# A change to a kernel

A Trainium2 kernel in raw Bass. Each change is traced through the code before it is run; then its result is given, and at the end why.

## The inputs

The reference program's inputs, by name, type and shape:

~~~text
x: float32 [8, 192, 48, 48]
L0_conv_in_proj_w: float32 [768, 192]
L0_conv_conv_w: float32 [384, 1, 3, 3]
L0_conv_conv_b: float32 [384]
L0_conv_x_proj_w: float32 [4, 44, 384]
L0_conv_dt_w: float32 [4, 384, 12]
L0_conv_dt_b: float32 [4, 384]
L0_conv_A_logs: float32 [1536, 16]
L0_conv_Ds: float32 [1536]
L0_conv_ln_w: float32 [384]
L0_conv_ln_b: float32 [384]
L0_conv_out_proj_w: float32 [192, 384]
L1_conv_w_qkv: float32 [576, 192]
L1_conv_b_qkv: float32 [576]
L1_conv_w_dw: float32 [576, 1, 3, 3]
L1_conv_b_dw: float32 [576]
L1_conv_w_proj: float32 [192, 192]
L1_conv_b_proj: float32 [192]
L1_conv_temperature: float32 [4, 1, 1]
~~~

## The kernel

This version passes the check below. Parts that the changes do not touch are left out, as marked.

~~~python
from contextlib import ExitStack
import numpy as np
import concourse.bass as bass
from concourse import mybir
F32 = mybir.dt.float32
BF16 = mybir.dt.bfloat16
ALU = mybir.AluOpType
ACT = mybir.ActivationFunctionType
ds = bass.ds
NB, C, H, W = 8, 192, 48, 48
L = H * W
CP = 96
CT = C // CP
DI = 384
J = DI // 128
K, N, R = 4, 16, 12
CH = 8 * W
NC = L // CH
HP = H + 2
PAD = HP * HP
JC = J * CH
HEADS, HD = 4, 48
PAIRS = HEADS // 2
MT = L // 128
QC = 2 * CH
QT = 6
GN_OPS = 21
LN65536 = 16.0 * float(np.log(2.0))
U = 0
DTS = U + 2 * J * L
DT0 = (64, 0, 96, 32)
ROWS = 4
ROWB = DTS + L
ROWC = ROWB + 2 * ROWS * CH
Y = ROWC + 2 * ROWS * CH
XS = Y + J * L
NH = 4
DEL, DU, HC, DBU, HB = (XS + i * JC for i in (0, 2, 4, 6, 10))
SCAN_END = HB + NH * JC
STG = Y
POOL_N = (1, 4, 6, 9, 12, 14)
DVE_N = tuple(i for i in range(N) if i not in POOL_N)
NP, ND = len(POOL_N), len(DVE_N)
Z = J * L
SQ = 0
XN0 = Y + J * L
PADS = PAD + 4
V = 0
XP2 = V + PAIRS * L
XN1 = XP2 + 3 * PADS
AREA = SCAN_END
X = AREA - CT * L
VT = X - MT * PAIRS * 128
KZ = VT - HEADS * L
Q = KZ - PAIRS * L
PB = Q - 4 * QC
XPAD = J * L
XF = XPAD + PADS + 8
WCUR = XF + CT * L
KS = XN1 + CT * L
# ... lines 61 to 63 left out
def build(nc, t, out):
    ctx = ExitStack()
    with ctx:
        def sb(name, shape, dt=F32):
            return ctx.enter_context(nc.sbuf_tensor(name, shape, dt))
        def sem(name):
            return ctx.enter_context(nc.semaphore(name))
# ... lines 71 to 76 left out
        d_sum = sb("d_sum", [128, J, 2])
# ... lines 78 to 91 left out
        b_pr = sb("b_pr", [CP, CT])
        t_q = sb("t_q", [128, PAIRS])
        t_all = sb("t_all", [128, HEADS])
        t_neg = sb("t_neg", [128, HEADS])
        hones = sb("hones", [128, 128])
        hind = sb("hind", [128, 2])
        ssel = sb("ssel", [128, 2])
        eps5 = sb("eps5", [128, 1])
        ntiny = sb("ntiny", [128, 1])
        stiny = sb("stiny", [128, 1])
        ones = sb("ones", [128, 1])
        ln_shift = sb("ln_shift", [128, 1])
        zeros = sb("zeros", [128, J])
        rows = nc.dram_tensor("bc_rows", (2, 4 * N, L), F32, kind="Internal").ap()
        hst = sb("hst", [128, N, J])
        gst = sb("gst", [CP, CT, 6, 6])
        gmv = sb("gmv", [CP, CT, 2])
        gdm = sb("gdm", [CP, CT])
        gd2 = sb("gd2", [CP, CT])
        gq = sb("gq", [CP, CT])
        gmean = sb("gmean", [CP, CT])
        glog = sb("glog", [CP, CT])
        grs = sb("grs", [CP, 2, CT])
        gnb = sb("gnb", [CP, 2, CT])
        area = sb("area", [128, AREA])
        ps = ctx.enter_context(nc.psum_tensor("ps", [128, 8, 512], F32))
        def ar(off, n, p0=0, p1=128):
            return area[p0:p1, off:off + n]
# ... lines 120 to 128 left out
        hb = ar(HB, NH * JC).rearrange("p (b j l) -> p b j l", b=NH, j=J)
# ... lines 130 to 150 left out
        consts = sem("consts")
        prepared = sem("prepared")
# ... lines 153 to 175 left out
        scan = sem("scan")
        dbus = sem("dbus")
        carry = sem("carry")
# ... lines 179 to 231 left out
        def alone(e):
            e.sem_inc(passed, 1)
        def barrier(e, b, i):
            alone(e)
            e.drain().then_inc(phase, 1)
            e.wait_ge(phase, b * 16 + 4 * (i + 1))
        def wait_stored(e, b):
            e.wait_ge(stored, b * 16 + 16)
        def wait_conv(e, b, j):
            e.wait_ge(conv, b * 54 + (18 * j + 18))
        def wait_cv2(e, b, i):
            e.wait_ge(cv2, b * 108 + (18 * i + 18))
        def snap(e, v):
            return v if isinstance(v, int) else e.snap(v)
        def conv_taps(e, base, i, done, src, dst, w, bias):
            base = snap(e, base + 18 * i)
            acc = dst.rearrange("p (h w) -> p h w", h=H)
            for tap in range(9):
                dy, dx = divmod(tap, 3)
                for half in range(2):
                    r = H // 2 * half
                    a, x = acc[:, r:r + H // 2], src[:, r + dy:r + dy + H // 2, dx:dx + W]
                    if tap == 0:
                        e.tensor_scalar(a, x, w[:, i, 0:1], bias[:, i:i + 1], ALU.mult, ALU.add).then_inc(done, 1)
                    else:
                        e.wait_ge(done, base + (2 * tap - 1 + half))
                        e.scalar_tensor_tensor(out=a, in0=x, scalar=w[:, i, tap:tap + 1], in1=a,
                                               op0=ALU.mult, op1=ALU.add).then_inc(done, 1)
        def conv_qkv(e, b, i):
            p, kind = divmod(i, 3)
            e.wait_ge(qk_ev, b * 36 + (6 * i + 6 + 2))
            conv_taps(e, b * 108, i, cv2, xp2[i % 3], (v_v[:, p], q_v[:, p], kz[:, 2 * p])[kind], w_dw, b_dw)
        def copy_vt(e, b, p, g):
            n = (min(4 * g + 4, MT) - 4 * g) * 128
            e.wait_ge(vt_mm, b * 10 + (5 * p + g + 1))
            e.activation(vt[:, p, 4 * g:min(4 * g + 4, MT)],
                         ps[:, 3 + g % 2, 0:n].rearrange("p (m c) -> p m c", c=128), ACT.Copy).then_inc(vt_ev, 1)
        def column_copy(e, b, j):
            wait_conv(e, b, J - 1)
            e.wait_ge(gel, b * 3 + (j + 1))
            return u_v[:, 1, j].rearrange("p (w h) -> p w h", w=W), u_v[:, 0, j].rearrange("p (h w) -> p w h", h=H)
        def walk(e, body):
            for k in range(K):
                last, nxt = ((k - 1, NC - 1) if k else None), ((k + 1, 0) if k < K - 1 else None)
                body(k, 0, 0, last, (k, 1))
                with e.Fori(0, 2) as cc:
                    c = e.snap(2 * cc)
                    body(k, c + 1, 1, (k, c), (k, c + 2))
                    body(k, c + 2, 0, (k, c + 1), (k, c + 3))
                body(k, NC - 1, 1, (k, NC - 2), nxt)
        def pos(k, c):
            return c * CH if k < 2 else (NC - 1) * CH - c * CH
        def rev(ap, k):
            return ap if k < 2 else ap[:, ::-1]
        ps3 = ps[:, 2:5, 0:CH]
        def y_chunk(k, c):
            if k % 2 == 0:
                return y_v[:, :, ds(pos(k, c), CH)]
            return y_v.rearrange("p j (h w) -> p j w h", h=H)[:, :, ds(c * 8 if k < 2 else (NC - 1) * 8 - c * 8, 8), :]
        def y_psum(k):
            p = ps[:, 5:8, 0:CH]
            return p if k % 2 == 0 else p.rearrange("p j (w h) -> p j w h", w=8)
        @block.sync
        def _(e):
            for dst, src in loads:
                e.dma_start(dst, src).then_inc(consts, 16)
            e.dma_start(xf, t["x"][0:1].rearrange("o (t p) l -> p (o t) l", p=CP)).then_inc(x_in, 16)
            def row_group(g, k, c, q, first, dst, landed):
                alone(e)
                e.dma_start(dst[:, q % 2], rows[k % 2:k % 2 + 1, 2 * N * (k // 2) + first + ROWS * q:
                                               2 * N * (k // 2) + first + ROWS * (q + 1), ds(pos(k, c), CH)]
                            .broadcast_to([128, ROWS, CH])).then_inc(landed[q % 2], 16)
            def b_group(g, k, c, q):
                e.wait_ge(dbus, g * 16 + (ROWS * q + ROWS))
                row_group(g, k, c, q, 0, row_b, b_in)
            def c_group(g, k, c, q):
                before = ROWS * ((q + 2) % 4) + ROWS
                e.wait_ge(hcp, g * NP + (NP * (q // 2) + sum(n < before for n in POOL_N)))
                alone(e)
                e.wait_ge(c_ps, g * ND + (ND * (q // 2) + sum(n < before for n in DVE_N)))
                row_group(g, k, c, q, N, row_c, c_in)
            def scan_rows(b):
                for o in range(2):
                    e.wait_ge(xp_dv, b * 12 + (6 * o + 8))
                    alone(e)
                    e.dma_start(rows[o], stage[:, o]).then_inc(rows_out[o], 16)
                e.wait_ge(rows_out[0], b * 16 + 16)
                alone(e)
                e.wait_ge(phase, b * 16 + 4)
                alone(e)
                b_group(e.snap(b * 24), 0, 0, 0)
                def body(k, c, par, last, nxt):
                    g = e.snap(b * 24 + (c + k * NC))
                    for q in range(4):
                        if q < 3:
                            b_group(g, k, c, q + 1)
                        elif nxt:
                            if nxt[0] != k and nxt[0] == 1:
                                e.wait_ge(rows_out[1], b * 16 + 16)
                                alone(e)
                            b_group(g + 1, *nxt, 0)
                        c_group(g, k, c, q)
                walk(e, body)
            def image(b, nxt):
                scan_rows(b)
                e.wait_ge(phase, b * 16 + 8)
                e.dma_start(x_v, t["x"][ds(b, 1)].rearrange("o (t p) l -> p (o t) l", p=CP)).then_inc(x_in, 16)
                wait_cv2(e, b, QT - 1)
                e.dma_start(xf, t["x"][ds(nxt, 1)].rearrange("o (t p) l -> p (o t) l", p=CP)).then_inc(x_in, 16)
                e.wait_ge(x2s, b * 12 + 16)
                e.dma_start(out[ds(b, 1)].rearrange("o (t p) l -> p (o t) l", p=CP), x_v).then_inc(stored, 16)
            with e.Fori(0, NB - 1) as b:
                image(b, b + 1)
                alone(e)
            image(NB - 1, NB - 1)
            e.wait_ge(stored, (NB + 1) * 16)
        @block.tensor
        def _(e):
            e.wait_ge(consts, 16 * len(loads))
            e.wait_ge(prepared, 13)
            def group_sum(b, q, step):
                e.wait_ge(gn_v, (b * 2 + q) * GN_OPS + (14 + 4 * step))
                e.matmul(ps[0:CP, 5, 8 * step:8 * step + CT], gmat[:], (gq[:], gmv[:, :, 0])[step == 0],
                         start=True, stop=True).then_inc(gn_p, 1)
            def in_proj_tile(n):
                e.wait_ge(w_st, n + 1)
                for q in range(3):
                    for s in range(2):
                        for k in range(CT):
                            m = e.matmul(ps[:, 2 * q + s, 0:CH], w_cur[:, k], xf[:, k, (2 * q + s) * CH:(2 * q + s + 1) * CH],
                                         start=k == 0, stop=k == CT - 1)
                    m.then_inc(in_mm, 1)
# ... lines 364 to 370 left out
            def front(b):
                for o in range(2):
                    e.wait_ge(gel if o == 0 else uwh, b * 3 + 3)
                    alone(e)
                    with e.Fori(0, 3) as cc:
                        for s in range(2):
                            e.wait_ge(xp_ev, b * 12 + cc * 2 + (6 * o + s + 1))
                            e.wait_ge(xp_dv, b * 12 + cc * 2 + (6 * o + s + 1))
                            for j in range(J):
                                m = e.matmul(ps[:, 2 * o + s, 0:CH], w_xp[:, j, o],
                                             u_v[:, o, j, ds(cc * 2 * CH + s * CH, CH)], start=j == 0, stop=j == J - 1)
                            m.then_inc(xp_mm, 1)
            def scan_phase(b):
                def delta_tile(k, c, j, bank=0):
                    e.matmul(ps[:, bank, 0:CH], w_dt[:, k, j * 128:(j + 1) * 128], dts[:, ds(pos(k, c), CH)],
                             start=True, stop=True).then_inc(dp_mm, 1)
                for j in range(J):
                    delta_tile(0, 0, j, 2 + j)
                def body(k, c, par, last, nxt):
                    g = e.snap(b * 24 + (c + k * NC))
                    g16, g3 = e.snap(g * 16), e.snap(g * 3)
                    gp, gd = e.snap(g * NP), e.snap(g * ND)
                    for i in range(N):
                        if i in POOL_N:
                            e.wait_ge(hcp, gp + (NP + POOL_N.index(i) + 1))
                            prod = hb[:, i % NH]
                        else:
                            e.wait_ge(hcs, gd + (1 + DVE_N.index(i) + 1))
                            prod = hc[:, DVE_N.index(i) % 2]
                        if i == 0:
                            e.wait_ge(yev, g + 1)
                        for j in range(J):
                            m = e.matmul(ps[:, 5 + j, 0:CH], ident[:], prod[:, j], start=i == 0, stop=i == N - 1)
                        m.then_inc(ysum, 1)
                        if nxt and i in (0, 2, 4):
                            e.wait_ge(dp_rd, g3 + (3 + i // 2))
                            delta_tile(*nxt, i // 2)
                        if i in (8, 10, 12):
                            j = (i - 8) // 2
                            if k == 0:
                                e.matmul(ps[:, 5 + j, 0:CH], d_diag[:, j], u_v[:, 0, j, ds(pos(k, c), CH)],
                                         start=False, stop=False)
                            else:
                                e.matmul(y_psum(k)[:, j], ident[:], y_chunk(k, c)[:, j], start=False, stop=False)
                walk(e, body)
            def back(b):
                alone(e)
                with e.Fori(0, 3) as cc:
                    for s in range(2):
                        e.wait_ge(cen, b * 6 + cc * 2 + (s + 1))
                        for j in range(J):
                            m = e.matmul(ps[:, 6 + s, 0:CH], mean_m[:], y_v[:, j, ds(cc * 2 * CH + s * CH, CH)],
                                         start=j == 0, stop=j == J - 1)
                        m.then_inc(mu_mm, 1)
                with e.Fori(0, 3) as cc:
                    for s in range(2):
                        e.wait_ge(sqs, b * 6 + cc * 2 + (s + 1))
                        e.wait_ge(nrm, b * 18 + cc * 6 + (3 * s + 3))
                        for j in range(J):
                            m = e.matmul(ps[:, s, 0:CH], mean_m[:], sq_v[:, j, ds(cc * 2 * CH + s * CH, CH)],
                                         start=j == 0, stop=j == J - 1)
                        m.then_inc(var_mm, 1)
                e.wait_ge(xnz, b * 2 + 2)
                e.wait_ge(cen, b * 6 + 8)
                alone(e)
                with e.Fori(0, 3) as cc:
                    for s in range(2):
                        for j in range(J):
                            e.wait_ge(z_ge, b * 18 + cc * 6 + (3 * s + j + 1))
                            for k in range(CT):
                                m = e.matmul(ps[:, 2 + 3 * s + j, 0:CH], w_in[:, k, DI + j * 128:DI + (j + 1) * 128],
                                             xn0[:, k, ds(cc * 2 * CH + s * CH, CH)], start=k == 0, stop=k == CT - 1)
                            m.then_inc(z_mm, 1)
                e.wait_ge(z_ge, b * 18 + 24)
                alone(e)
                with e.Fori(0, 3) as cc:
                    for s in range(2):
                        e.wait_ge(gate, b * 18 + cc * 6 + (3 * s + 3))
                        for h in range(CT):
                            e.wait_ge(x1s, b * 12 + cc * 4 + (2 * s + h + 1))
                            for j in range(J):
                                m = e.matmul(ps[0:CP, 2 * s + h, 0:CH], w_out[:, j, h * CP:(h + 1) * CP],
                                             y_v[:, j, ds(cc * 2 * CH + s * CH, CH)], start=j == 0, stop=j == J - 1)
                            m.then_inc(o_mm, 1)
# ... lines 455 to 459 left out
                def qkv(i):
                    with e.Fori(0, 3) as cc:
                        for s in range(2):
                            e.wait_ge(qk_ev, b * 36 + cc * 2 + (6 * i + s + 1))
                            for k in range(CT):
                                m = e.matmul(ps[:, 6 + s, 0:CH], w_qkv[:, k, i * 128:(i + 1) * 128],
                                             xn1[:, k, ds(cc * 2 * CH + s * CH, CH)], start=k == 0, stop=k == CT - 1)
                            m.then_inc(qk_mm, 1)
                def transpose_v(p, g):
                    if g >= 2:
                        e.wait_ge(vt_ev, b * 10 + (5 * p + g - 1))
                    for m in range(4 * g, min(4 * g + 4, MT)):
                        i = e.matmul(ps[:, 3 + g % 2, (m % 4) * 128:(m % 4) * 128 + 128],
                                     v_v[:, p, m * 128:(m + 1) * 128], ident[:], start=True, stop=True)
                    i.then_inc(vt_mm, 1)
                def q_norm(p, c):
                    if c == 0:
                        e.wait_ge(qsq, b * 4 + 2 * p + 1)
                    if c >= 2:
                        e.wait_ge(n_ac, b * 36 + (18 * p + 3 * c - 3))
                    e.matmul(ps[:, c % 2, 0:CH], hones[:], sqq[p][:, c * CH:(c + 1) * CH],
                             start=True, stop=True).then_inc(n_mm, 1)
                def k_norms(p):
                    e.wait_ge(qsq, b * 4 + 2 * p + 2)
                    for m in range(MT):
                        i = e.matmul(ps[:, 2, 2 * m:2 * m + 2], sqk[p][:, m * 128:(m + 1) * 128], hind[:],
                                     start=True, stop=True)
                    i.then_inc(n_mm, 1)
                def row_sums(p):
                    e.wait_ge(o_ev, b * 6 + (3 * p + 3 + 1))
                    for m in range(MT):
                        i = e.matmul(ps[:, 6 - 5 * p, 2 * m:2 * m + 2], q_v[:, p, m * 128:(m + 1) * 128], ssel[:],
                                     start=True, stop=True)
                    i.then_inc(r_mm, 1)
                def spread_inverses(p):
                    e.wait_ge(r_v, b * 4 + (2 * p + 2))
                    for g in range(5):
                        q = 5 * p + g
                        if g >= 2:
                            e.wait_ge(on, b * 10 + (q - 1))
                        for m in range(4 * g, min(4 * g + 4, MT)):
                            i = e.matmul(ps[:, 6 - 4 * p + g % 2, (m % 4) * 128:(m % 4) * 128 + 128],
                                         spread[:, p, m], ident[:], start=True, stop=True)
                        i.then_inc(r_mm, 1)
# ... lines 504 to 541 left out
                        def scores(w):
                            m, h = divmod(w, 2)
                            e.wait_ge(ex, base + (w + 1))
                            if p == 1 and w < 3:
                                e.wait_ge(in_ev, b * 9 + c * 3 + (3 * J + 1 + w))
                            for s in range(2):
                                i = e.matmul(ps[:, 2 * (w % 3) + s, 0:CH], kz[:, 2 * p + h, m * 128:(m + 1) * 128],
                                             q_v[:, p, ds(c * QC + s * CH, CH)], start=True, stop=True)
                            i.then_inc(s_mm, 1)
                        def values(w):
                            m, h = divmod(w, 2)
                            e.wait_ge(ex, base + (w + 4))
                            if w == 0:
                                e.wait_ge(o_ev, turn + 1)
                            for s in range(2):
                                i = e.matmul(ps[64 * h:64 * h + 64, 6 + s, 0:CH], vt[:, p, m, 64 * h:64 * h + 64],
                                             pb[:, w % 4, s * CH:(s + 1) * CH], start=m == 0, stop=m == MT - 1)
                            i.then_inc(pv, 1)
# ... lines 560 to 583 left out
                        wait_stored(e, b)
                        alone(e)
                    f(b)
                    barrier(e, b, i)
        @block.vector
        def _(e):
            e.memset(ones[:], 1.0).then_inc(prepared, 1)
            e.memset(eps5[:], 1e-5).then_inc(prepared, 1)
            e.memset(ntiny[:], -1e-24).then_inc(prepared, 1)
            e.memset(stiny[:], 65536e-24).then_inc(prepared, 1)
            e.memset(ln_shift[:], 0.5 * LN65536).then_inc(prepared, 1)
            e.wait_ge(consts, 16 * len(loads))
            e.memset(zeros[:], 0.0).then_inc(prepared, 1)
            e.scalar_tensor_tensor(out=t_neg[:], in0=t_all[:], scalar=-1.0, in1=t_all[:],
                                   op0=ALU.mult, op1=ALU.min).then_inc(prepared, 1)
            e.tensor_tensor(d_sum[:], d_skip[:, :, 0:2], d_skip[:, :, 2:4], ALU.add).then_inc(prepared, 1)
            e.wait_ge(prepared, 8)
            e.tensor_tensor(d_sum[:, :, 0], d_sum[:, :, 0], d_sum[:, :, 1], ALU.add).then_inc(prepared, 1)
            e.wait_ge(prepared, 9)
            for j in range(J):
                e.tensor_scalar(d_diag[:, j], ident[:], d_sum[:, j, 0:1], None, ALU.mult).then_inc(prepared, 1)
            e.wait_ge(exp_a, 1)
            e.tensor_scalar(a_neg[:], a_neg[:], -1.0, None, ALU.mult).then_inc(prepared, 1)
            for s, v in ((xp_dv, 2), (scan, 3), (hcs, 1), (yev, 1), (cen, 2), (x1s, 4), (x2s, 4), (nrm, 6), (stored, 16)):
                e.sem_inc(s, v)
            e.wait_ge(prepared, 13)
            def channel_stats(x):
                for k in range(CT):
                    for i in range(6):
                        e.bn_stats(gst[:, k, i], x[:, k, i * CH:(i + 1) * CH]).then_inc(gn_v, 1)
            def groupnorm(b, q, x, xn, between=lambda: None):
                g = snap(e, (b * 2 + q) * GN_OPS)
                e.wait_ge(gn_v, g + 12)
                alone(e)
                for k in range(CT):
                    e.bn_aggr(gmv[:, k], gst[:, k].rearrange("p a c -> p (a c)")).then_inc(gn_v, 1)
                e.wait_ge(gn_v, g + 14)
                e.wait_ge(gn_p, b * 4 + (2 * q + 1))
                e.tensor_tensor(gdm[:], gmv[:, :, 0], ps[0:CP, 5, 0:CT], ALU.subtract).then_inc(gn_v, 1)
                e.tensor_copy(gmean[:], ps[0:CP, 5, 0:CT]).then_inc(gn_v, 1)
                e.wait_ge(gn_v, g + 16)
                e.tensor_tensor(gd2[:], gdm[:], gdm[:], ALU.mult).then_inc(gn_v, 1)
                e.wait_ge(gn_v, g + 17)
                e.tensor_tensor(gq[:], gd2[:], gmv[:, :, 1], ALU.add).then_inc(gn_v, 1)
                between()
                e.wait_ge(gn_a, b * 4 + (2 * q + 2))
                e.scalar_tensor_tensor(out=gnb[:, q], in0=gmean[:], scalar=-1.0, in1=grs[:, q],
                                       op0=ALU.mult, op1=ALU.mult).then_inc(gn_v, 1)
                e.wait_ge(gn_v, g + 19)
                for k in range(CT):
                    e.tensor_scalar(xn[:, k], x[:, k], grs[:, q, k:k + 1], gnb[:, q, k:k + 1],
                                    ALU.mult, ALU.add).then_inc(gn_v, 1)
            def conv_tiles(b):
                e.wait_ge(pad0, b + 1)
                for j in range(J):
                    e.wait_ge(in_ev, b * 9 + (3 * j + 3))
                    conv_taps(e, b * 54, j, conv, xpad, u_v[:, 0, j], w_cv, b_cv)
# ... lines 641 to 644 left out
            def front(b):
                o, u = column_copy(e, b, 0)
                e.tensor_copy(o, u).then_inc(uwh, 1)
                for o in range(2):
                    alone(e)
                    with e.Fori(0, 3) as cc:
                        for s in range(2):
                            m = e.snap(b * 12 + cc * 2 + (6 * o + s))
                            e.wait_ge(xp_mm, m + 1)
                            e.tensor_copy(stage[:, o, ds(cc * 2 * CH + s * CH, CH)],
                                          ps[0:4 * N, 2 * o + s, 0:CH]).then_inc(xp_dv, 1)
            def scan_phase(b):
                def delta(g, par):
                    e.wait_ge(dp_a, g * 9 + 9)
                    e.scalar_tensor_tensor(out=dlt[:, par], in0=dlt[:, par], scalar=0.0, in1=du[:, par],
                                           op0=ALU.max, op1=ALU.add).then_inc(dp_v, 1)
                delta(e.snap(b * 24), 0)
                def body(k, c, par, last, nxt):
                    g = e.snap(b * 24 + (c + k * NC))
                    g16, g48, gd = e.snap(g * 16), e.snap(g * 48), e.snap(g * ND)
                    for i in range(N):
                        e.wait_ge(dbus, g16 + (8 + i + 1))
                        e.wait_ge(carry, g16 + (i + 1))
                        e.wait_ge(carry, g16 + (i + 13))
                        if (i - NH) % N in POOL_N:
                            e.wait_ge(ysum, g16 + (N + i - NH + 1))
                        for j in range(J):
                            e.wait_ge(da, g48 + (3 * i + j + 1))
                            e.tensor_tensor_scan(rev(hb[:, i % NH, j], k), rev(ps[:, 2 + j, 0:CH], k),
                                                 rev(dbu[:, i % NH, j], k), hst[:, i, j:j + 1],
                                                 ALU.mult, ALU.add).then_inc(scan, 1)
                        if i == 0 and last:
                            times_c(g - 1, N - 1)
                        if i >= 1:
                            times_c(g, i - 1)
                        if nxt and i == 11:
                            delta(g + 1, 1 - par)
                def times_c(g, i):
                    if i in POOL_N:
                        return
                    d = DVE_N.index(i)
                    n = DVE_N[d - 2] - (N if d < 2 else 0)
                    e.wait_ge(scan, g * 48 + (3 + 3 * i + 3))
                    e.wait_ge(c_ps, g * ND + (ND + d + 1))
                    e.wait_ge(ysum, g * 16 + (N + n + 1))
                    e.tensor_tensor(hc[:, d % 2], hb[:, i % NH], ps[:, 1:2, 0:CH].broadcast_to([128, J, CH]),
                                    ALU.mult).then_inc(hcs, 1)
                walk(e, body)
                times_c(e.snap(b * 24 + 23), N - 1)
            def back(b):
                alone(e)
                with e.Fori(0, 3) as cc:
                    for s in range(2):
                        o = y_v[:, :, ds(cc * 2 * CH + s * CH, CH)]
                        e.wait_ge(mu_mm, b * 6 + cc * 2 + (s + 1))
                        e.tensor_tensor(o, o, ps[:, 6 + s:7 + s, 0:CH].broadcast_to([128, J, CH]),
                                        ALU.subtract).then_inc(cen, 1)
                e.wait_ge(cen, b * 6 + 8)
                alone(e)
                with e.Fori(0, 3) as cc:
                    for s in range(2):
                        e.wait_ge(rsd, b * 12 + cc * 4 + (2 * s + 2))
                        for j in range(J):
                            o = y_v[:, j, ds(cc * 2 * CH + s * CH, CH)]
                            e.scalar_tensor_tensor(out=o, in0=o, scalar=ln_w[:, j:j + 1], in1=ps[:, s, 0:CH],
                                                   op0=ALU.mult, op1=ALU.mult).then_inc(nrm, 1)
                e.wait_ge(nrm, b * 18 + 24)
                alone(e)
                with e.Fori(0, 3) as cc:
                    for s in range(2):
                        for j in range(J):
                            o = y_v[:, j, ds(cc * 2 * CH + s * CH, CH)]
                            e.wait_ge(z_ge, b * 18 + cc * 6 + (3 * s + j + 7))
                            e.scalar_tensor_tensor(out=o, in0=o, scalar=ln_b[:, j:j + 1],
                                                   in1=z_v[:, j, ds(cc * 2 * CH + s * CH, CH)],
                                                   op0=ALU.add, op1=ALU.mult).then_inc(gate, 1)
                e.wait_ge(x_in, b * 32 + 32)
                alone(e)
                with e.Fori(0, 3) as cc:
                    for s in range(2):
                        for h in range(CT):
                            xo = x_v[:, h, ds(cc * 2 * CH + s * CH, CH)]
                            e.wait_ge(o_mm, b * 12 + cc * 4 + (2 * s + h + 1))
                            e.tensor_tensor(xo, xo, ps[0:CP, 2 * s + h, 0:CH], ALU.add).then_inc(x1s, 1)
                        for h in range(CT):
                            e.wait_ge(x1s, b * 12 + cc * 4 + (2 * s + h + 5))
                            e.bn_stats(gst[:, h, ds(cc * 2 + s, 1)].rearrange("p a c -> p (a c)"),
                                       x_v[:, h, ds(cc * 2 * CH + s * CH, CH)]).then_inc(gn_v, 1)
            def attention(b):
                groupnorm(b, 1, x_v, xn1)
                e.wait_ge(kclr, b + 1)
                def scale_q(p):
                    e.wait_ge(n_ac, b * 36 + (18 * p + 18))
                    wait_cv2(e, b, 3 * p + 1)
                    e.scalar_tensor_tensor(out=q_v[:, p], in0=q_v[:, p], scalar=t_q[:, p:p + 1], in1=sqq[p],
                                           op0=ALU.mult, op1=ALU.mult).then_inc(qn, 1)
                def invert_sums(p):
                    e.wait_ge(r_mm, b * 12 + (6 * p + 1))
                    e.reciprocal(kn[:, p], ps[:, 6 - 5 * p, 0:2 * MT]).then_inc(r_v, 1)
                    e.wait_ge(r_v, b * 4 + (2 * p + 1))
                    e.tensor_copy(spread[:, p].rearrange("p m (h c) -> p (m h) c", h=2),
                                  kn[:, p].rearrange("p (m c) -> p m c", c=1).broadcast_to([128, 2 * MT, 64]))\
                        .then_inc(r_v, 1)
                def divide(p):
                    for g in range(5):
                        n = (min(4 * g + 4, MT) - 4 * g) * 128
                        o = q_v[:, p, g * 512:g * 512 + n]
                        e.wait_ge(r_mm, b * 12 + (6 * p + g + 2))
                        e.tensor_tensor(o, o, ps[:, 6 - 4 * p + g % 2, 0:n], ALU.mult).then_inc(on, 1)
                def newton_k(p):
                    n = e.snap(b * 8 + 4 * p)
                    e.wait_ge(k_ac, b * 6 + (3 * p + 3))
                    e.tensor_tensor(kr, ksc[:, p], ksc[:, p], ALU.mult).then_inc(k_v, 1)
                    e.wait_ge(k_v, n + 1)
                    e.scalar_tensor_tensor(out=kr, in0=kn[:, p], scalar=1e-24, in1=kr,
                                           op0=ALU.add, op1=ALU.mult).then_inc(k_v, 1)
                    e.wait_ge(k_v, n + 2)
                    e.tensor_scalar(kr, kr, -0.5, 1.5, ALU.mult, ALU.add).then_inc(k_v, 1)
                    e.wait_ge(k_v, n + 3)
                    e.tensor_tensor(ksc[:, p], ksc[:, p], kr, ALU.mult).then_inc(k_v, 1)
                for i in range(3):
                    conv_qkv(e, b, i)
                wait_cv2(e, b, 2)
                e.wait_ge(vt_mm, b * 10 + 5)
                e.wait_ge(n_mm, b * 14 + 1)
                e.tensor_tensor(sqk[0], kz[:, 0], kz[:, 0], ALU.mult).then_inc(qsq, 1)
                scale_q(0)
                newton_k(0)
                for i in range(3, 6):
                    conv_qkv(e, b, i)
                    if i > 3:
                        wait_cv2(e, b, i)
                        a, sq = (q_v[:, 1], sqq[1]) if i == 4 else (kz[:, 2], sqk[1])
                        e.tensor_tensor(sq, a, a, ALU.mult).then_inc(qsq, 1)
                e.wait_ge(x_in, b * 32 + 48)
                channel_stats(xf)
# ... lines 781 to 787 left out
                divide(1)
                for c in range(NC):
                    for h in range(CT):
                        xo = x_v[:, h, c * CH:(c + 1) * CH]
                        e.wait_ge(p_mm, b * 12 + (2 * c + h + 1))
                        e.scalar_tensor_tensor(out=xo, in0=ps[0:CP, 4 + 2 * (c % 2) + h, 0:CH], scalar=b_pr[:, h:h + 1],
                                               in1=xo, op0=ALU.add, op1=ALU.add).then_inc(x2s, 1)
            with e.Fori(0, NB) as b:
                for i, f in enumerate((front, scan_phase, back, attention)):
                    if i == 1:
                        wait_stored(e, b)
                        alone(e)
                    f(b)
                    barrier(e, b, i)
        @block.scalar
        def _(e):
            e.wait_ge(consts, 16 * len(loads))
            e.activation(a_neg[:], a_neg[:], ACT.Exp).then_inc(exp_a, 1)
            for s, v in ((z_ge, 6), (qk_ev, 2), (ex, 3), (o_ev, 1), (xp_ev, 2), (c_ps, ND)):
                e.sem_inc(s, v)
            e.wait_ge(prepared, 13)
            def group_std(b, q):
                e.wait_ge(gn_p, b * 4 + (2 * q + 2))
                e.activation(glog[:], ps[0:CP, 5, 8:8 + CT], ACT.Ln, bias=eps5[0:CP]).then_inc(gn_a, 1)
                e.wait_ge(gn_a, b * 4 + (2 * q + 1))
                e.activation(grs[:, q], glog[:], ACT.Exp, scale=-0.5).then_inc(gn_a, 1)
            def pad_tile(n):
                for q in range(3):
                    e.wait_ge(in_mm, n * 3 + (q + 1))
                    e.activation(xpad[:, 16 * q + 1:16 * q + 17, 1:1 + W].rearrange("p (a h) w -> p a h w", a=2),
                                 ps[:, 2 * q:2 * q + 2, 0:CH].rearrange("p a (h w) -> p a h w", w=W),
                                 ACT.Copy).then_inc(in_ev, 1)
            e.preload_act_table_set("natural_log_exp_and_others")
            group_std(0, 0)
# ... lines 822 to 825 left out
            def front(b):
# ... lines 827 to 831 left out
                o, u = column_copy(e, b, 2)
                e.activation(o, u, ACT.Copy).then_inc(uwh, 1)
                for o in range(2):
                    with e.Fori(0, 3) as cc:
                        for s in range(2):
# ... lines 837 to 839 left out
                            e.activation(dts[64 - 64 * o:128 - 64 * o, ds(at, CH)], ps[64:128, q, 0:CH],
                                         ACT.Copy).then_inc(xp_ev, 1)
            def scan_phase(b):
                def softplus(g, par, k, op, j, bank=0):
                    x, y = dlt[:, par, j], du[:, par, j]
                    if op == "x":
                        e.wait_ge(dp_mm, g * 3 + (j + 1))
                        e.activation(x, ps[:, bank, 0:CH], ACT.Identity, bias=b_dt[:, j, k:k + 1]).then_inc(dp_rd, 1)
                    elif op == "abs":
                        e.wait_ge(dp_rd, g * 3 + (j + 1))
                        e.activation(y, x, ACT.Abs).then_inc(dp_a, 1)
                    elif op == "exp":
                        e.wait_ge(dp_a, g * 9 + (j + 1))
                        e.activation(y, y, ACT.Exp, scale=-1.0).then_inc(dp_a, 1)
                    else:
                        e.wait_ge(dp_a, g * 9 + (j + 4))
                        e.activation(y, y, ACT.Ln, bias=1.0).then_inc(dp_a, 1)
                when = {3: (("x", 0),), 4: (("abs", 0),), 5: (("x", 1),), 6: (("abs", 1),), 7: (("x", 2),),
                        8: (("abs", 2), ("exp", 0)), 9: (("exp", 1), ("exp", 2)), 10: (("ln", 0), ("ln", 1)),
                        11: (("ln", 2),)}
                def hold_state(k, c, i):
                    src = zeros[:] if isinstance(c, int) and c == NC - 1 else hb[:, i % NH, :, CH - 1 if k < 2 else 0]
                    e.activation(hst[:, i], src, ACT.Copy).then_inc(carry, 1)
                def c_copy(g, i):
                    if i in POOL_N:
                        return
                    d = DVE_N.index(i)
                    q = i // ROWS
                    e.wait_ge(c_in[q % 2], g * 32 + (16 * (q // 2) + 16))
                    e.wait_ge(hcs, g * ND + (d + 1))
                    e.activation(ps[:, 1, 0:CH], row_c[:, q % 2, i % ROWS], ACT.Copy).then_inc(c_ps, 1)
                def store_y(k, c, n):
                    e.wait_ge(ysum, n + N)
                    e.activation(y_chunk(k, c), y_psum(k), ACT.Copy).then_inc(yev, 1)
                alone(e)
                e.preload_act_table_set("natural_log_exp_and_others")
# ... lines 876 to 879 left out
                for o in range(2):
                    e.wait_ge(rows_out[o], b * 16 + 16)
                def body(k, c, par, last, nxt):
                    g = e.snap(b * 24 + (c + k * NC))
                    g16, g48 = e.snap(g * 16), e.snap(g * 48)
                    e.wait_ge(dp_v, g + 1)
                    for i in range(N):
                        for j in range(J):
                            e.wait_ge(scan, g48 + (3 * i + j + 1))
                            e.activation(ps[:, 2 + j, 0:CH], dlt[:, par, j], ACT.Exp,
                                         scale=a_neg[:, j, k, i:i + 1]).then_inc(da, 1)
                        if i == 0 and last:
                            hold_state(*last, N - 1)
                            c_copy(g - 1, N - 1)
                        if i >= 1:
                            hold_state(k, c, i - 1)
                            c_copy(g, i - 1)
                        if i == 2 and last:
                            store_y(*last, g16)
                        if nxt and i == 4:
                            e.wait_ge(dbus, g16 + 8)
                        if nxt:
                            for op, j in when.get(i, ()):
                                softplus(g + 1, 1 - par, nxt[0], op, j)
                walk(e, body)
                e.wait_ge(scan, b * 1152 + (1152 + 3))
                hold_state(K - 1, NC - 1, N - 1)
                c_copy(e.snap(b * 24 + 23), N - 1)
                store_y(K - 1, NC - 1, b * 384 + 384)
            def back(b):
                with e.Fori(0, 3) as cc:
                    for s in range(2):
                        e.wait_ge(cen, b * 6 + cc * 2 + (s + 3))
                        e.activation(sq_v[:, :, ds(cc * 2 * CH + s * CH, CH)], y_v[:, :, ds(cc * 2 * CH + s * CH, CH)],
                                     ACT.Square).then_inc(sqs, 1)
                with e.Fori(0, 3) as cc:
                    for s in range(2):
                        e.wait_ge(var_mm, b * 6 + cc * 2 + (s + 1))
                        e.activation(ps[:, s, 0:CH], ps[:, s, 0:CH], ACT.Ln, bias=eps5[:]).then_inc(rsd, 1)
                        e.wait_ge(rsd, b * 12 + cc * 4 + (2 * s + 1))
                        e.activation(ps[:, s, 0:CH], ps[:, s, 0:CH], ACT.Exp, scale=-0.5).then_inc(rsd, 1)
                e.preload_act_table_set("gelu_and_others")
                with e.Fori(0, 3) as cc:
                    for s in range(2):
                        for j in range(J):
                            e.wait_ge(z_mm, b * 18 + cc * 6 + (3 * s + j + 1))
                            e.activation(z_v[:, j, ds(cc * 2 * CH + s * CH, CH)], ps[:, 2 + 3 * s + j, 0:CH],
                                         ACT.Gelu).then_inc(z_ge, 1)
                e.preload_act_table_set("natural_log_exp_and_others")
            def attention(b):
                group_std(b, 1)
                def pad_qkv(i):
                    if i >= 3:
                        wait_cv2(e, b, i - 3)
                    alone(e)
                    with e.Fori(0, 3) as cc:
                        for s in range(2):
                            e.wait_ge(qk_mm, b * 36 + cc * 2 + (6 * i + s + 1))
                            e.activation(xp2[i % 3][:, ds(cc * 16 + (8 * s + 1), 8), 1:1 + W],
                                         ps[:, 6 + s, 0:CH].rearrange("p (h w) -> p h w", w=W),
                                         ACT.Identity, bias=b_qkv[:, i:i + 1]).then_inc(qk_ev, 1)
                def root(x, y, z, w, done, n):
                    e.activation(y, x, ACT.Relu, bias=ntiny[:]).then_inc(done, 1)
                    e.wait_ge(done, n + 1)
                    e.activation(z, y, ACT.Ln, scale=65536.0, bias=stiny[:]).then_inc(done, 1)
                    e.wait_ge(done, n + 2)
                    e.activation(w, z, ACT.Exp, scale=-0.5, bias=ln_shift[:]).then_inc(done, 1)
                def q_norm(p, c):
                    e.wait_ge(n_mm, b * 14 + (7 * p + c + 1))
                    s = ps[:, c % 2, 0:CH]
                    root(s, s, s, sqq[p][:, c * CH:(c + 1) * CH], n_ac,
                         b * 36 + (18 * p + 3 * c))
                def k_norms(p):
                    e.wait_ge(n_mm, b * 14 + (7 * p + 7))
                    root(ps[:, 2, 0:2 * MT], kn[:, p], ksc[:, p], ksc[:, p], k_ac, b * 6 + 3 * p)
                for p in range(PAIRS):
# ... lines 956 to 978 left out
                    with e.Fori(0, 3) as c:
# ... lines 980 to 992 left out
                        e.activation(q_v[:, p, ds(c * QC, QC)].rearrange("p (s l) -> p s l", s=2),
                                     ps[:, 6:8, 0:CH], ACT.Copy).then_inc(o_ev, 1)
            with e.Fori(0, NB) as b:
                for i, f in enumerate((front, scan_phase, back, attention)):
                    if i == 1:
                        wait_stored(e, b)
                        alone(e)
                    f(b)
                    barrier(e, b, i)
        @block.gpsimd
        def _(e):
            e.memset(hst[:], 0.0).then_inc(carry, 16)
            for s, v in ((dbus, 8), (ysum, N), (pv, 4), (hcp, NP)):
                e.sem_inc(s, v)
            e.wait_ge(prepared, 13)
            def clear_border(v):
                e.memset(v[..., 0:1, :], 0.0)
                e.memset(v[..., HP - 1:HP, :], 0.0)
                e.memset(v[..., 1:HP - 1, 0:1], 0.0)
                return e.memset(v[..., 1:HP - 1, HP - 1:HP], 0.0)
            def stage_weights(j):
                e.tensor_tensor(w_cur, w_in[:, :, j * 128:(j + 1) * 128],
                                ones[0:CP, 0:1, None].broadcast_to([CP, CT, 128]), ALU.mult).then_inc(w_st, 1)
            def next_conv(b):
                alone(e)
                clear_border(xpad).then_inc(pad0, 1)
                for j in range(1, J):
                    e.wait_ge(in_ev, b * 9 + 3 * j)
                    stage_weights(j)
            stage_weights(0)
            next_conv(0)
            def front(b):
                o, u = column_copy(e, b, 1)
                e.tensor_tensor(o, u, ones[:, 0:1, None].broadcast_to([128, W, H]), ALU.mult).then_inc(uwh, 1)
            def scan_phase(b):
                def delta_u(g, par, k, c):
                    e.wait_ge(dp_v, g + 1)
                    e.tensor_tensor(du[:, par], dlt[:, par], u_v[:, k % 2, :, ds(pos(k, c), CH)], ALU.mult)\
                        .then_inc(dp_u, 1)
                g0 = e.snap(b * 24)
                delta_u(g0, 0, 0, 0)
                e.wait_ge(dp_u, g0 + 1)
                def delta_u_b(g, i, par):
                    q = i // ROWS
                    e.wait_ge(b_in[q % 2], g * 32 + (16 * (q // 2) + 16))
                    e.tensor_tensor(dbu[:, i % NH], du[:, par],
                                    row_b[:, q % 2, i % ROWS:i % ROWS + 1].broadcast_to([128, J, CH]),
                                    ALU.mult).then_inc(dbus, 1)
                def times_c(g, i):
                    q = i // ROWS
                    e.wait_ge(c_in[q % 2], g * 32 + (16 * (q // 2) + 16))
                    e.wait_ge(scan, g * 48 + (3 + 3 * i + 3))
                    e.wait_ge(carry, g * 16 + (N + i + 1))
                    e.tensor_tensor(hb[:, i % NH], hb[:, i % NH],
                                    row_c[:, q % 2, i % ROWS:i % ROWS + 1].broadcast_to([128, J, CH]),
                                    ALU.mult).then_inc(hcp, 1)
                for i in range(3):
                    delta_u_b(g0, i, 0)
                def body(k, c, par, last, nxt):
                    g = e.snap(b * 24 + (c + k * NC))
                    for i in range(N):
                        if i < N - 3 or nxt:
                            if i == N - 3:
                                e.wait_ge(dp_u, g + 2)
                            e.wait_ge(scan, g * 48 + (3 * i + 3))
                            if i < N - 3:
                                delta_u_b(g, i + 3, par)
                            else:
                                delta_u_b(g + 1, i + 3 - N, 1 - par)
                        if i in POOL_N:
                            times_c(g, i)
                        if nxt and i == 12:
                            delta_u(g + 1, 1 - par, *nxt)
                walk(e, body)
            def back(b):
                e.wait_ge(x_in, b * 32 + 32)
                alone(e)
                for k in range(CT):
                    e.tensor_scalar(xn0[:, k], x_v[:, k], grs[:, 0, k:k + 1], gnb[:, 0, k:k + 1],
                                    ALU.mult, ALU.add).then_inc(xnz, 1)
            def attention(b):
                alone(e)
# ... lines 1075 to 1080 left out
                for p in range(PAIRS):
                    wait_cv2(e, b, 3 * p + 2)
                    e.tensor_tensor(kz[64:128, 2 * p + 1], kz[64:128, 2 * p], ones[64:128, :].broadcast_to([64, L]),
                                    ALU.mult).then_inc(kzs, 1)
                    e.wait_ge(kzs, b * 4 + (2 * p + 1))
                    e.wait_ge(qsq, b * 4 + (2 * p + 2))
# ... lines 1087 to 1104 left out
    def col(a):
        return np.ascontiguousarray(np.moveaxis(a.reshape(J, 128, *a.shape[1:]), 0, 1))
    def heads(a, fill=0.0):
        o = np.full((QT * 128,) + a.shape[1:], fill, f)
        for s in range(3):
            for h in range(HEADS):
                at = ((h // 2) * 3 + (1, 2, 0)[s]) * 128 + 64 * (h % 2)
                o[at:at + HD] = a[s * C + h * HD:s * C + (h + 1) * HD]
        return o
# ... lines 1114 to 1155 left out
def kernel(**inputs):
# ... lines 1157 to 1160 left out
    for name, a in layouts({k: np.asarray(v) for k, v in inputs.items()}).items():
        a = np.ascontiguousarray(a)
        arrays[f"in_{name}"] = a
        t[name] = nc.dram_tensor(f"in_{name}", a.shape, F32, kind="ExternalInput").ap()
    out = nc.dram_tensor("out", (NB, C, L), F32, kind="ExternalOutput").ap()
# ... lines 1166 to 1169 left out
~~~

## The check

Each version is built for the chip and then run in the instruction-level simulator with its race detector on. The run must end, and the outputs must be finite and agree with the reference within bounds. A version can fail by a data race, a semaphore race, a deadlock, NaN or inf, wrong values, a read of memory that it has not written, or a refusal by the build. The simulator fills memory that was never written with NaN and refuses most reads of bytes that still belong to an earlier tile.

## Change 1, to the kernel above

~~~diff
--- before.py
+++ after.py
@@ -101,7 +101,6 @@
         stiny = sb("stiny", [128, 1])
         ones = sb("ones", [128, 1])
         ln_shift = sb("ln_shift", [128, 1])
-        zeros = sb("zeros", [128, J])
         rows = nc.dram_tensor("bc_rows", (2, 4 * N, L), F32, kind="Internal").ap()
         hst = sb("hst", [128, N, J])
         gst = sb("gst", [CP, CT, 6, 6])
@@ -593,7 +592,7 @@
             e.memset(stiny[:], 65536e-24).then_inc(prepared, 1)
             e.memset(ln_shift[:], 0.5 * LN65536).then_inc(prepared, 1)
             e.wait_ge(consts, 16 * len(loads))
-            e.memset(zeros[:], 0.0).then_inc(prepared, 1)
+            e.memset(hst[:], 0.0).then_inc(prepared, 1)
             e.scalar_tensor_tensor(out=t_neg[:], in0=t_all[:], scalar=-1.0, in1=t_all[:],
                                    op0=ALU.mult, op1=ALU.min).then_inc(prepared, 1)
             e.tensor_tensor(d_sum[:], d_skip[:, :, 0:2], d_skip[:, :, 2:4], ALU.add).then_inc(prepared, 1)
@@ -857,9 +856,6 @@
                 when = {3: (("x", 0),), 4: (("abs", 0),), 5: (("x", 1),), 6: (("abs", 1),), 7: (("x", 2),),
                         8: (("abs", 2), ("exp", 0)), 9: (("exp", 1), ("exp", 2)), 10: (("ln", 0), ("ln", 1)),
                         11: (("ln", 2),)}
-                def hold_state(k, c, i):
-                    src = zeros[:] if isinstance(c, int) and c == NC - 1 else hb[:, i % NH, :, CH - 1 if k < 2 else 0]
-                    e.activation(hst[:, i], src, ACT.Copy).then_inc(carry, 1)
                 def c_copy(g, i):
                     if i in POOL_N:
                         return
@@ -889,10 +885,8 @@
                             e.activation(ps[:, 2 + j, 0:CH], dlt[:, par, j], ACT.Exp,
                                          scale=a_neg[:, j, k, i:i + 1]).then_inc(da, 1)
                         if i == 0 and last:
-                            hold_state(*last, N - 1)
                             c_copy(g - 1, N - 1)
                         if i >= 1:
-                            hold_state(k, c, i - 1)
                             c_copy(g, i - 1)
                         if i == 2 and last:
                             store_y(*last, g16)
@@ -902,8 +896,6 @@
                             for op, j in when.get(i, ()):
                                 softplus(g + 1, 1 - par, nxt[0], op, j)
                 walk(e, body)
-                e.wait_ge(scan, b * 1152 + (1152 + 3))
-                hold_state(K - 1, NC - 1, N - 1)
                 c_copy(e.snap(b * 24 + 23), N - 1)
                 store_y(K - 1, NC - 1, b * 384 + 384)
             def back(b):
@@ -1041,11 +1033,18 @@
                 def times_c(g, i):
                     q = i // ROWS
                     e.wait_ge(c_in[q % 2], g * 32 + (16 * (q // 2) + 16))
-                    e.wait_ge(scan, g * 48 + (3 + 3 * i + 3))
                     e.wait_ge(carry, g * 16 + (N + i + 1))
                     e.tensor_tensor(hb[:, i % NH], hb[:, i % NH],
                                     row_c[:, q % 2, i % ROWS:i % ROWS + 1].broadcast_to([128, J, CH]),
                                     ALU.mult).then_inc(hcp, 1)
+                def hold_state(g, c, k, i):
+                    e.wait_ge(scan, g * 48 + (3 + 3 * i + 3))
+                    if isinstance(c, int) and c == NC - 1:
+                        alone(e)
+                        e.memset(hst[:, i], 0.0).then_inc(carry, 1)
+                    else:
+                        e.tensor_tensor(hst[:, i], hb[:, i % NH, :, CH - 1 if k < 2 else 0], ones[:].broadcast_to([128, J]),
+                                        ALU.mult).then_inc(carry, 1)
                 for i in range(3):
                     delta_u_b(g0, i, 0)
                 def body(k, c, par, last, nxt):
@@ -1059,6 +1058,7 @@
                                 delta_u_b(g, i + 3, par)
                             else:
                                 delta_u_b(g + 1, i + 3 - N, 1 - par)
+                        hold_state(g, c, k, i)
                         if i in POOL_N:
                             times_c(g, i)
                         if nxt and i == 12:
~~~

### Trace

1. The hunks in order.
- Hunk 1 drops the SBUF tensor `zeros` [128, J].
- Hunk 2 turns the vector engine's setup `memset(zeros[:], 0.0)` into `memset(hst[:], 0.0)`, still `then_inc(prepared, 1)`.
- Hunk 3 removes the scalar engine's `hold_state` (source `zeros` or `hb`, destination `hst`, semaphore `carry`).
- Hunk 4 removes its two calls in the scalar body.
- Hunk 5 removes `wait_ge(scan, b * 1152 + (1152 + 3))` and the final hold.
- Hunk 6 removes the scan wait in the Pool `times_c` and adds a Pool `hold_state(g, c, k, i)` that waits on `scan`, writes `hst[:, i]` and increments `carry`.
- Hunk 7 calls it at every i of the Pool body, before `times_c`.

2. Name check for hunk 1. The printed uses of `zeros` were the setup memset and the scalar source, and both are gone. The `prepared` count is five memsets, then `hst`, `t_neg`, `d_sum` = 8, which meets `wait_ge(prepared, 8)`. The second `d_sum` makes 9, three `d_diag` make 12, and `a_neg` makes 13. Every `prepared` threshold keeps its meaning.

3. Hunk 2: who else writes `hst` during setup? The first line of the gpsimd block is in no hunk and still stands: `e.memset(hst[:], 0.0).then_inc(carry, 16)`. Two engines therefore write all N*J = 48 words per partition. Does any chain order them?
- Vector before Pool would need Pool to wait on something from vector before its memset. Pool's memset is its first instruction, and `e.wait_ge(prepared, 13)` comes after it.
- Pool before vector would need vector to wait on `carry`, or on something that follows Pool's memset. Before its `hst` memset, vector has only `e.wait_ge(consts, 16 * len(loads))`. `consts` is incremented by sync's load DMAs, which start the sync block and wait for nothing from Pool.
- Vector's first waits on `carry` are in `scan_phase`, long after.

No path exists in either direction. The Trainium skill's overview says the engines run independently and are ordered only through semaphores, and that unsynchronised access to the same memory is a hazard. Probably Pool finishes first, because the loads take time, but that is timing and not an order. Both writes store 0.0, so the values cannot differ; the pair is still an unordered write-write on the same bytes. This suspicion stays open as a finding.

4. Could the pair be ordered later, before use? Pool passes `prepared` 13 before any `hold_state`, vector passes `prepared` 13 before its scans, and the scans wait on `carry`, so later readers are ordered after both memsets. That protects readers and does not order the two writers.

5. Hunk 6, the count of `carry`. The start value is 16. The hold at (g, i) brings it to 16 + 16g + i + 1.
- Scan (0, 0) waits for 1 and 13, both met by 16.
- Scan (0, 4) waits for 17, which is hold (0, 0): the slot `hb[:, 0]` has been read before it is overwritten.
- Scan (1, 0) waits for 17 and 29. The first is hold (0, 0), which supplies `hst[:, 0]`; the second is hold (0, 12), which has read slot 0.
- Scan (23, 15) waits for 384 and 396. Hold (23, 11) gives 16 + 368 + 12 = 396.
- The total per image is 24 * 16 = 384, so image 1 starts at base b*24*16 as before.

The counts close.

6. The wait of `hold_state`: `scan >= g*48 + 3 + 3*i + 3`. `scan` starts at 3, so at (0, 0) this is 6, all three j scans of i = 0. At (0, 15) it is 51, and at (23, 15) it is 1104 + 51 = 1155 = 1152 + 3, the threshold of the removed scalar wait. The read of `hb` and the overwrite of `hst[:, i]` both follow the scans that wrote and read them.

7. The removed wait in Pool `times_c`: does the in-place multiply of `hb[:, i % NH]` still follow scan i and the hold? It keeps `wait_ge(carry, g * 16 + (N + i + 1))`, reached only by hold (g, i), which itself waited for scan i. In the branch with `c == NC - 1` the memset does not read `hb`, but it is issued after the same scan wait on the same queue. For i = 1, g = 0 the value is 18, after the holds of 0 and 1. Closed by the carry wait.

8. Can Pool now deadlock? Pool at i first waits for scan i-1 and issues `delta_u_b(g, i + 3)`, then waits for scan i. Scan i needs `dbu` number i, produced at trip i-3 or by the prologue (i = 0, 1, 2). It also needs carry i-4, `da` from scalar, and at slots whose i-4 is in `POOL_N` the `ysum` of that product.
- For i = 5, `ysum` of n = 1 needs Pool's `times_c(g, 1)`, done at trip 1.
- `delta_u` at i = 12 waits for `dp_v` g + 2, issued by vector after scan 11.
- At i = 13, `dp_u >= g + 2` is met by that same `delta_u`.

No cycle appears in the printed lines.

9. Scalar after the removals. `c_copy(g, i - 1)` has its own waits on `c_in` and `hcs`; the exponentials wait on `scan`. Bank 1 is overwritten only after `hcs` reports that the previous multiply has read it. The last `c_copy` is i = 15, not in `POOL_N`, with d = 9, waiting for hcs at 23*10 + 10, which is reached from its initial 1 plus 239 products. `store_y` waits on `ysum`. None relied on the removed scan wait.

10. Operands of the Pool hold: `hst[:, i]` is [128, 3], `hb[:, i % NH, :, CH - 1]` is [128, 3] and `ones[:].broadcast_to([128, J])` matches. All are in SBUF, which GpSimd may use. Multiplying by 1.0 keeps the state. For k >= 2 the column is 0, matching the reversed scan. The argument order (g, c, k, i) matches the call, and the integer test for NC - 1 is true only for the final chunk of each direction, so the reset to zero falls where it did.

11. Is there a semaphore race on `carry`? All increments now come from Pool in its own order, so that closes.

12. Weighing. The carried-state move is sound in counts, slots and values. The setup is not: vector's new `memset(hst[:], 0.0)` and Pool's kept `memset(hst[:], 0.0)` have no semaphore chain between them, on every schedule. The race detector should report it at the start of the run, ahead of any result. The values would be right, so the only route to a pass is a detector that overlooks this pair. The forecast is a data race on `hst`.

Verdict before the run: it fails with a data race (chance of passing: 10 in 100).

### Result

The version failed with a data race.

~~~text
RaceCondition: Single-core race (core 0)
WRITE(hst) without proper synchronization with prior op WRITE(hst) which is Pool instruction #5, but this WRITE is only synchronized with Pool instructions through #4.
Prior Instruction I-21087 :  PL Memset out=[dt.float32@hst_set:[[48, 128], [1, 48]]] mode=Const constant=0  update:S[carry]+=16
Current Instruction I-6868 : DVE Memset wait:S[consts]>=400 out=[dt.float32@hst_set:[[48, 128], [1, 48]]] mode=Const constant=0  update:S[prepared]++1
~~~

## Trying a fix

Step 3 found it: the DVE memset waits only for `consts` >= 400, and the Pool memset of `hst`, which carries `carry` += 16, is the prior write. One writer must go. Keeping vector's, as the change intends, requires Pool to raise `carry` by 16 without writing.

~~~diff
--- before.py
+++ after.py
@@ -994,6 +994,5 @@
         @block.gpsimd
         def _(e):
-            e.memset(hst[:], 0.0).then_inc(carry, 16)
-            for s, v in ((dbus, 8), (ysum, N), (pv, 4), (hcp, NP)):
+            for s, v in ((carry, 16), (dbus, 8), (ysum, N), (pv, 4), (hcp, NP)):
                 e.sem_inc(s, v)
             e.wait_ge(prepared, 13)
~~~

In the setup only vector now clears `hst`. Its own wait for `prepared` 13 precedes its scans, and Pool's precedes every `hold_state`. `carry` still starts at 16 and rises only on Pool, so the later thresholds keep their meaning. The new risk is that `carry` no longer vouches for the clearing, which `prepared` now does. A fault of the moved hold, hidden until now, remains possible but no printed line shows one. Chance of passing: 86 in 100.

The patched version passed the check.

The run confirms that vector's memset of `hst` can stand alone; the patched version was not run on a chip. It cures the fault, adds no order and gives up no part of the change. "One writer must go" is too strong: `e.wait_ge(carry, 16)` on vector before its memset would, by the printed lines, order the two writes as well, since Pool's memset waits for nothing of vector's.

## Why change 1 failed

Two engines' writes to the same bytes need a semaphore chain even when the values agree: the detector's rule, given by the message. Before the change vector cleared `zeros`, so Pool was the one setup writer of `hst`.

A chip would likely give right values (not run). Both writes store zeros. Pool's first hold and vector's first scan each follow their own engine's wait for `prepared`, and the scans wait for `carry`, so no later access can meet an unfinished memset.

The trace in hindsight. The forecast was right. Step 3 decided it, by looking for a chain in both directions and finding none; step 4 rightly separated protected readers from unordered writers. One remark in step 3 is too strong: Pool's memset is the first instruction of its printed block, but the message numbers it #5, so it is not Pool's first instruction; the conclusion does not rest on this.

Recounted: `prepared` reaches 8 and 13; `carry` reaches 17, 29 and 396; `scan` reaches 6, 51 and 1155; `hcs` needs 240, from 1 plus 239. The patched version keeps the Pool `hold_state` and all these thresholds, so its pass settles in the simulator the doubts of steps 5 to 11 on counts, deadlock and operands.

To carry over. When a setup memset is pointed at an existing buffer, look in every other engine's code for a read or a write of it that is already there, and require a semaphore chain between the two, even if both are writes that store the same value. If one of the two instructions is then dropped, keep the increment it carried, or recount every threshold of that semaphore.
